# Row-major attention scratch, wider lead-phase staging for the Q/K splits, later Q/K evacuation in the steady loop, and a negated-mean form of the layer norm scale

A Trainium2 kernel in raw Bass, reviewed for correctness before it was run.

## The reference

~~~python
import numpy as np
import jax
import jax.numpy as jnp
def _softmax(x, axis=-1):
    return jax.nn.softmax(x, axis=axis)
def _gelu(x):
    return jax.nn.gelu(x, approximate=True)
def _silu(x):
    return jax.nn.silu(x)
def _sigmoid(x):
    return jax.nn.sigmoid(x)
def _layernorm(x, axis=-1, eps=1e-05):
    m = jnp.mean(x, axis=axis, keepdims=True)
    v = jnp.var(x, axis=axis, keepdims=True)
    return (x - m) / jnp.sqrt(v + eps)
def _scatter_add(tgt, idx, src, axis=0):
    return tgt.at[idx].add(src)
def _segment_sum(src, seg, n):
    return jax.ops.segment_sum(src, seg, n)
kernel_name = 'mk_cond_seq_d1_seqx_r2_88543b'
def setup_inputs(seed: int=0):
    np.random.seed(seed)
    _w = jnp.asarray
    def _rec_inputs():
        import jax
        import jax.numpy as jnp
        _rk = jax.random.key(seed)
        x = -0.0002928 + 1 * jax.random.normal(jax.random.fold_in(_rk, 1), (4, 1024, 512), jnp.float32)
        _lenS = 1024 - jax.random.randint(jax.random.fold_in(_rk, 7), (4,), 0, max(1, 1024 // 4) + 1, jnp.int32)
        _lenS2 = 1024 - jax.random.randint(jax.random.fold_in(_rk, 8), (4,), 0, max(1, 1024 // 4) + 1, jnp.int32)
        cond_1024 = 0.0061147 + 1.02565 * jax.random.normal(jax.random.fold_in(_rk, 11), (4, 512), jnp.float32)
        return (x, cond_1024)
    x, cond_1024 = _rec_inputs()
    def _L0_cond_setup():
        import jax, jax.numpy as jnp
        import numpy as np
        EPS = 1e-05
        def _sln(h, w, ln_g, ln_b, Wg, bg, Wb, bb):
            mu = jnp.mean(h, axis=-1, keepdims=True)
            var = jnp.mean((h - mu) ** 2, axis=-1, keepdims=True)
            ln = (h - mu) / jnp.sqrt(var + EPS) * ln_g + ln_b
            gamma = (w @ Wg.T + bg)[:, None, :]
            beta = (w @ Wb.T + bb)[:, None, :]
            return gamma * ln + beta
        key = jax.random.key(seed)
        ks = jax.random.split(key, 20)
        B, N, D = (4, 512, 512)
        F = 4 * D
        s = lambda fan: 1.0 / np.sqrt(fan)
        inp = {'hidden': jax.random.normal(ks[0], (B, N, D), jnp.float32), 'w': jax.random.normal(ks[1], (B, D), jnp.float32), 'ln_g': jnp.ones((D,), jnp.float32), 'ln_b': jnp.zeros((D,), jnp.float32), 'Wg': jax.random.normal(ks[2], (D, D), jnp.float32) * s(D), 'bg': jnp.zeros((D,), jnp.float32), 'Wb': jax.random.normal(ks[3], (D, D), jnp.float32) * s(D), 'bb': jnp.zeros((D,), jnp.float32), 'Wqkv': jax.random.normal(ks[4], (3 * D, D), jnp.float32) * s(D), 'bqkv': jnp.zeros((3 * D,), jnp.float32), 'Wp': jax.random.normal(ks[5], (D, D), jnp.float32) * s(D), 'bp': jnp.zeros((D,), jnp.float32), 'W1': jax.random.normal(ks[6], (F, D), jnp.float32) * s(D), 'b1': jnp.zeros((F,), jnp.float32), 'W2': jax.random.normal(ks[7], (D, F), jnp.float32) * s(F), 'b2': jnp.zeros((D,), jnp.float32), 'num_heads': 16}
        return inp
    _L0_cond_all = _L0_cond_setup()
    _L0_cond_in = {k: v for k, v in _L0_cond_all.items() if k in ('ln_g', 'ln_b', 'Wg', 'bg', 'Wb', 'bb', 'Wqkv', 'bqkv', 'Wp', 'bp', 'W1', 'b1', 'W2', 'b2')}
    del _L0_cond_all
    return {'x': x, 'cond_1024': cond_1024, 'L0_cond_ln_g': _L0_cond_in['ln_g'], 'L0_cond_ln_b': _L0_cond_in['ln_b'], 'L0_cond_Wg': _L0_cond_in['Wg'], 'L0_cond_bg': _L0_cond_in['bg'], 'L0_cond_Wb': _L0_cond_in['Wb'], 'L0_cond_bb': _L0_cond_in['bb'], 'L0_cond_Wqkv': _L0_cond_in['Wqkv'], 'L0_cond_bqkv': _L0_cond_in['bqkv'], 'L0_cond_Wp': _L0_cond_in['Wp'], 'L0_cond_bp': _L0_cond_in['bp'], 'L0_cond_W1': _L0_cond_in['W1'], 'L0_cond_b1': _L0_cond_in['b1'], 'L0_cond_W2': _L0_cond_in['W2'], 'L0_cond_b2': _L0_cond_in['b2']}
def reference(x, cond_1024, L0_cond_ln_g, L0_cond_ln_b, L0_cond_Wg, L0_cond_bg, L0_cond_Wb, L0_cond_bb, L0_cond_Wqkv, L0_cond_bqkv, L0_cond_Wp, L0_cond_bp, L0_cond_W1, L0_cond_b1, L0_cond_W2, L0_cond_b2):
    import jax
    import jax.numpy as jnp
    def _L0_cond_ref(hidden, w, ln_g, ln_b, Wg, bg, Wb, bb, Wqkv, bqkv, Wp, bp, W1, b1, W2, b2, num_heads):
        import jax, jax.numpy as jnp
        import numpy as np
        EPS = 1e-05
        def _sln(h, w, ln_g, ln_b, Wg, bg, Wb, bb):
            mu = jnp.mean(h, axis=-1, keepdims=True)
            var = jnp.mean((h - mu) ** 2, axis=-1, keepdims=True)
            ln = (h - mu) / jnp.sqrt(var + EPS) * ln_g + ln_b
            gamma = (w @ Wg.T + bg)[:, None, :]
            beta = (w @ Wb.T + bb)[:, None, :]
            return gamma * ln + beta
        B, N, D = hidden.shape
        hd = D // num_heads
        h = _sln(hidden, w, ln_g, ln_b, Wg, bg, Wb, bb)
        qkv = (h @ Wqkv.T + bqkv).reshape(B, N, num_heads, hd, 3)
        q = jnp.moveaxis(qkv[..., 0], 2, 1)
        k = jnp.moveaxis(qkv[..., 1], 2, 1)
        v = jnp.moveaxis(qkv[..., 2], 2, 1)
        energy = jnp.einsum('bhqd,bhkd->bhqk', q, k)
        att = jax.nn.softmax(energy, axis=-1) / D ** 0.5
        out = jnp.einsum('bhqk,bhkd->bhqd', att, v)
        out = jnp.moveaxis(out, 1, 2).reshape(B, N, D)
        out = out @ Wp.T + bp
        h1 = out + hidden
        h2 = _sln(h1, w, ln_g, ln_b, Wg, bg, Wb, bb)
        return h2 + h1
    x = _L0_cond_ref(x, cond_1024, L0_cond_ln_g, L0_cond_ln_b, L0_cond_Wg, L0_cond_bg, L0_cond_Wb, L0_cond_bb, L0_cond_Wqkv, L0_cond_bqkv, L0_cond_Wp, L0_cond_bp, L0_cond_W1, L0_cond_b1, L0_cond_W2, L0_cond_b2, 16)
    return x
_drawn_inputs = setup_inputs
def setup_inputs(seed=0):
    import zlib
    import numpy as np
    out = dict(_drawn_inputs(seed))
    spreads = {'L0_cond_ln_g': (1.0, 0.2),
     'L0_cond_ln_b': (0.0, 0.1),
     'L0_cond_bg': (0.0, 0.1),
     'L0_cond_bb': (0.0, 0.1),
     'L0_cond_bqkv': (0.0, 0.8),
     'L0_cond_bp': (0.0, 0.1),
     'L0_cond_b1': (0.0, 0.1),
     'L0_cond_b2': (0.0, 0.1)}
    factors = {}
    for name, (base, spread) in spreads.items():
        noise = np.random.default_rng([zlib.crc32(name.encode()), seed]).standard_normal(out[name].shape)
        drawn = base * np.exp(spread * noise) if base else spread * noise
        out[name] = jnp.asarray(drawn.astype(out[name].dtype))
    for name, factor in factors.items():
        out[name] = (out[name] * factor).astype(out[name].dtype)
    return out
~~~

## The kernel before

This version passed the check below.

Parts that the change does not touch are left out, as marked.

~~~python
from contextlib import ExitStack
import concourse.bass as bass
from concourse import mybir
ALU = mybir.AluOpType
ACT = mybir.ActivationFunctionType
AX = mybir.AxisListType
F32 = mybir.dt.float32
FR = mybir.dt.float32r
F16 = mybir.dt.float16
BF16 = mybir.dt.bfloat16
EPS = 1e-05
PROB_LIFT = 8.0
SPLIT = [(0, 0), (0, 1), (1, 0)]
PAIR_STAGE = {0: (0, 0), 2: (1, 0), 4: (2, 0), 5: (2, 1), 7: (3, 0), 8: (3, 1), 10: (4, 0), 11: (4, 1),
              13: (5, 0), 14: (5, 1), 16: (6, 0), 17: (6, 1), 19: (7, 0), 20: (7, 1)}
OUT_STAGE = {22: (0, 0), 24: (0, 1), 25: (0, 2), 27: (1, 0), 29: (1, 1), 30: (1, 2)}
LN_STEP = {5: 0, 13: 1}
V_MIDDLE_STEP = {22: 0, 24: 1}
OUT_STATS_STEP = {27: 0, 31: 1}
SUM_LAG = 3
def conditioned_attention(nc, x, cond, ln_g, ln_b, Wg, bg, Wb, bb, Wqkv, bqkv, Wp, bp, out):
    B, N, D = x.shape
    HD = 32
    H = D // HD
    DC = D // 128
    NV = B * H
    NT = B * N // 128
    ITERS = NV // 4
    PAIRS = NT // 2
    LEAD = N // 256 + 1
    VP = 3 * HD + 1
    NL = 2 * HD + 1
    ATT_SCALE = float(D) ** -0.5
    LAST_TILES = PAIRS - LEAD
    FIRST_OUTS = H // 4
    x_rows = x.rearrange("b n d -> (b n) d")
    out_rows = out.rearrange("b n d -> (b n) d")
    qk_d = nc.dram_tensor("qk_scratch", [4, B, D, N], F32, kind="Internal").ap()
    v_d = nc.dram_tensor("v_scratch", [NV, 128, N // 128, VP], BF16, kind="Internal").ap()
    att_d = nc.dram_tensor("att_scratch", [NV, N, HD], F32, kind="Internal").ap()
    gb_d = nc.dram_tensor("gain_bias_scratch", [PAIRS, 2, D], F32, kind="Internal").ap()
    mark_d = nc.dram_tensor("mark_scratch", [2, 1, 16], F32, kind="Internal").ap()
    att_tiles = att_d.rearrange("(b h) (t p) d -> b t p h d", b=B, p=128)
    qk_heads = qk_d.rearrange("w b (h d) n -> w (b h) d n", d=HD)
    qk_pairs = qk_d.rearrange("w b (c p) (t n) -> w b t p c n", p=128, n=256)
    v_tiles = v_d.rearrange("(b h) p t c -> b t p h c", b=B)
    with ExitStack() as ctx:
        def sb(name, shape, dt=F32):
            return ctx.enter_context(nc.sbuf_tensor(name, shape, dt))
        def sem(name):
            return ctx.enter_context(nc.semaphore(name))
        ps_st = ctx.enter_context(nc.psum_tensor("ps_st", [128, 2, 2, 512], F32))
        ps_a = ctx.enter_context(nc.psum_tensor("ps_a", [128, 2, 512], F32))
        ps_o = ctx.enter_context(nc.psum_tensor("ps_o", [128, 4, 128], F32))
        ps_w = ctx.enter_context(nc.psum_tensor("ps_w", [128, 512], F32))
        ident = sb("ident", [128, 128])
        wqkv_s = sb("wqkv_s", [128, 2, 3, DC, 512], FR)
        wp_s = sb("wp_s", [128, 2, DC, 512], FR)
        eps_s = sb("eps_s", [128, 1])
        minus_half = sb("minus_half", [128, 1])
        bqk_s = sb("bqk_s", [128, DC, 3])
        bv_s = sb("bv_s", [128, D])
        bp_s = sb("bp_s", [128, D])
        gq_s = sb("gq_s", [128, 2, D])
        go_s = sb("go_s", [128, 2, D])
        q_stack = sb("q_stack", [128, 4, N], FR)
        k_stack = sb("k_stack", [128, 4, N], FR)
        v_head = sb("v_head", [128, 4, N // 128, VP], BF16)
        p32 = sb("p32", [128, 4, 1024])
# ... lines 70 to 72 left out
        neg_max = sb("neg_max", [128, 2, 8])
        max_parts = sb("max_parts", [128, 2, 16], FR)
        max_rows = sb("max_rows", [16, 2, 128], FR)
        o_sum = sb("o_sum", [128, 4, HD])
        o_rcp = sb("o_rcp", [128, 4])
        o_out = sb("o_out", [128, 2, 4, HD])
        x_tile = sb("x_tile", [128, 2, D])
        h_tile = sb("h_tile", [128, 2, D])
        bn_t = sb("bn_t", [128, 2, 6])
        mv_t = sb("mv_t", [128, 2, 2])
        std_t = sb("std_t", [128, 2, 1])
        hT_s = sb("hT_s", [128, 2, DC, 256], FR)
        qkT_s = sb("qkT_s", [128, 2, 2, 512], FR)
        v_rest = sb("v_rest", [128, 2, 512])
        v_parts = sb("v_parts", [128, 2, H, VP], BF16)
        att_t = sb("att_t", [128, 2, D])
        res_t = sb("res_t", [128, 2, D])
        oT_s = sb("oT_s", [128, 2, DC, 128], FR)
        h1_t = sb("h1_t", [128, 2, D])
        y_t = sb("y_t", [128, 2, D])
        obn_t = sb("obn_t", [128, 2, 6])
        omv_t = sb("omv_t", [128, 2, 2])
        ostd_t = sb("ostd_t", [128, 2, 1])
        small4 = [att_t[0:4, 0, :], att_t[0:4, 1, :], h1_t[0:4, 0, :], res_t[0:4, 0, :], res_t[0:4, 1, :]]
        condT = sb("condT", [128, DC, 4])
        id_ready = sem("id_ready")
        ones_set = sem("ones_set")
        id_zero = sem("id_zero")
        s_small = sem("s_small")
# ... lines 102 to 151 left out
        ONE = 1
        start_at_one = [*qk_out, *v_out, v_pool, out_turned, out_lo, out_summed, out_pool, last_chain, last_out]
        PAIR_BEFORE = 8
# ... lines 155 to 162 left out
        NG = 2 * DC
# ... lines 164 to 167 left out
        A_LEAD = 16 + 8 + 1
# ... lines 169 to 171 left out
        LEAD_STAGE = dict(enumerate([(0, 0), (1, 0)] + [(f, part) for f in range(2, 8) for part in range(2)]))
        LEAD_STEPS = 16
        LEAD_SPAN = {s + 3: (2 * s, 2 * s + 2) for s in range(9)} | {
# ... lines 175 to 181 left out
        def ring_uses(i, s, k, last):
            uses = []
            for pos, ahead, item in ring_items(k):
# ... lines 185 to 187 left out
                uses.append((i + (s + ahead) // 4, (s + ahead) % 4, item,
                             A_LEAD + 17 * (4 * i + s) + pos - gone, (A_LEAD + 17 * s + pos) % 2))
            return uses
        def evacuated(stages, step):
            stage = stages.get(step - 1)
            return stage[0] if stage and (stage[1] == 1 or stage[0] < 2) else None
        LEAD_BANK = [ps_st[:, 0, 0, :], ps_st[:, 0, 1, :], ps_st[:, 1, 0, :], ps_st[:, 1, 1, :],
                     ps_st[:, 0, 0, :], ps_st[:, 0, 1, :], ps_w[:], ps_o[:].rearrange("p t c -> p (t c)")]
        LEAD_BEFORE = [4 - 8, 5 - 8, 2 - 8, 3 - 8, 0, 1, 6 - 8, 7 - 8]
        def bank_of(fill, lead):
            return LEAD_BANK[fill] if lead else ps_w[:]
        def turned_bank(a, end):
            return ps_st[:, 0, a, :] if end else ps_w[:]
        def turned_rows(a, end):
            return hT_s[:, :, :, a * 128:(a + 1) * 128] if end else oT_s[:]
        def projected_bank(a, end):
            return ps_a[:, a, :] if end else ps_w[:]
        block = ctx.enter_context(nc.Block())
        @block.sync
        def _(sp):
# ... lines 208 to 218 left out
            for a in range(2):
                sp.dma_start(x_tile[:, a, :], x_rows[a * 128:(a + 1) * 128, :]).then_inc(x_in[a], 16)
            for c in range(8, len(chunks)):
                sp.wait_ge(w_turned, c - 7)
# ... lines 223 to 227 left out
            sp.wait_ge(gain_stored, 16 * (PAIRS // B))
            def at_tile(tiles, T):
                per = N // 128
                part = tiles[bass.ds(T // per, 1), bass.ds(T % per, 1)]
                return part.rearrange("b t p c n -> (b t p) c n")
            def load_x(pair, a):
                sp.dma_start(x_tile[:, a, :], x_rows[bass.ds((2 * pair + a) * 128, 128), :]).then_inc(x_in[a], 16)
            def load_gain(dst, dst_sem, pair):
                src = gb_d[bass.ds(pair, 1), :, :].rearrange("a c d -> a (c d)")
                sp.dma_start(dst[:].rearrange("p c d -> p (c d)"),
                             src.to_broadcast([128, 2 * D])).then_inc(dst_sem, 16)
            def store_rows(pair, fill):
                w, half = (fill - 2) // 2, fill % 2
                per = N // 256
                sp.wait_ge(tile_ev, 8 * pair + fill + 1 + PAIR_BEFORE)
                for part in range(2):
                    dst = qk_pairs[2 * w + part, bass.ds(pair // per, 1), bass.ds(pair % per, 1), :, 2 * half:2 * half + 2, :]
                    sp.dma_start(dst.rearrange("b t p c n -> (b t p) c n"),
                                 qkT_s[:, half, part, :].bitcast(F32).rearrange("p (c n) -> p c n", n=256)
                                 ).then_inc(qk_out[half], 16)
            def store_v(pair, a):
                sp.wait_ge(v_pool, 4 * pair + 3 + a + ONE)
                sp.dma_start(at_tile(v_tiles, 2 * pair + a), v_parts[:, a]).then_inc(v_out[a], 16)
            def wait_pairs(pairs):
                for s in range(2):
                    sp.wait_ge(qk_out[s], 64 * pairs + ONE)
                    sp.wait_ge(v_out[s], 16 * pairs + ONE)
            def load_stacks(v, s):
                for row, part in ((0, 0), (1, 0), (2, 1)):
                    sp.dma_start(q_stack[row * HD:(row + 1) * HD, s, :].bitcast(F32),
                                 qk_heads[part, bass.ds(v, 1)].rearrange("a d n -> (a d) n")).then_inc(qk_in[s], 16)
                for row, part in ((0, 2), (1, 3), (2, 2)):
                    sp.dma_start(k_stack[row * HD:(row + 1) * HD, s, :].bitcast(F32),
                                 qk_heads[part, bass.ds(v, 1)].rearrange("a d n -> (a d) n")).then_inc(qk_in[s], 16)
            def load_v(v, s):
                sp.dma_start(v_head[:, s, :, :], v_d[bass.ds(v, 1)].rearrange("a p t c -> (a p) t c")
                             ).then_inc(v_in[s], 16)
            def store_row(v, s):
                sp.wait_ge(max_chain, 4 * v + 4)
                for part in range(2):
                    sp.dma_start(q_stack[96 + part:97 + part, s, :].bitcast(F32),
                                 max_rows[8 * part:8 * part + 8, s % 2, :].bitcast(F32)).then_inc(row_in[s % 2], 16)
            def store_att(v, half):
                sp.wait_ge(o_chain, 3 * (2 * v + half) + 3)
                sp.dma_start(att_d[bass.ds(v, 1), half * 512:(half + 1) * 512, :].rearrange(
                    "a (t p) d -> p (a t) d", p=128), o_out[:, half, :, :]).then_inc(att_out[half], 16)
            def load_out(pair, a):
                sp.wait_ge(out_turned, 2 * pair - 1 + a + ONE if a else 2 * pair + ONE)
                sp.dma_start(att_t[:, a, :].rearrange("p (h d) -> p h d", h=H),
                             at_tile(att_tiles, 2 * pair + a)).then_inc(att_in[a], 16)
                sp.wait_ge(out_summed, 2 * pair - 1 + a + ONE if a else 2 * pair + ONE)
                sp.dma_start(res_t[:, a, :], x_rows[bass.ds((2 * pair + a) * 128, 128), :]).then_inc(res_in[a], 16)
            def store_last(m):
                sp.wait_ge(last_chain, 3 * (m - (ITERS - FIRST_OUTS)) + 3 + ONE)
                sp.dma_start(out_rows[bass.ds((2 * m + 1) * 128, 128), :], y_t[:, 1, :]).then_inc(last_out, 16)
            load_gain(gq_s, gq_in, 0)
            with sp.Fori(0, LEAD - 1) as p:
                sp.wait_ge(ln_pool, 8 * p + 8)
                load_gain(gq_s, gq_in, p + 1)
                for a in range(2):
                    load_x(p + 1, a)
                for fill in range(2, 6):
                    store_rows(p, fill)
                for a in range(2):
                    store_v(p, a)
            sp.wait_ge(ln_pool, 8 * LEAD)
            load_gain(gq_s, gq_in, LEAD)
            for a in range(2):
                load_x(LEAD, a)
            wait_pairs(LEAD - 1)
            for v in range(3):
                load_stacks(v, v)
                load_v(v, v)
            for fill in range(2, 6):
                store_rows(LEAD - 1, fill)
            store_row(0, 0)
            for a in range(2):
                store_v(LEAD - 1, a)
            def iteration(i, tiles, norms, outs, first=False, last=False):
                pair = i - FIRST_OUTS
                for s in range(4):
                    u = 4 * i + s
                    for k in range(8):
                        step = 8 * s + k
                        if step == 0:
                            if norms:
                                sp.wait_ge(ln_pool, 8 * (i + LEAD + 1))
                                load_gain(gq_s, gq_in, i + LEAD + 1)
                                for a in range(2):
                                    load_x(i + LEAD + 1, a)
                            wait_pairs(i + LEAD if tiles else PAIRS)
                        if k == 0 and not (first and s == 0):
                            store_att(u - 1, 0)
# ... lines 321 to 328 left out
                        if k == 6 and not (last and s == 3):
                            store_row(u + 1, (s + 1) % 4)
                        if outs and step == 8:
                            sp.wait_ge(out_pool, 10 * pair + ONE)
                            load_gain(go_s, go_in, pair)
                            for half in range(2):
                                sp.wait_ge(att_out[half], 64 * i)
                            for a in range(2):
                                load_out(pair, a)
                        if tiles:
                            for fill in range(2, 6):
                                if evacuated(PAIR_STAGE, step - 1) == fill:
                                    store_rows(i + LEAD, fill)
                            if step in (24, 26):
                                store_v(i + LEAD, step // 2 - 12)
            iteration(0, True, True, False, first=True)
            with sp.Fori(1, FIRST_OUTS) as i:
                iteration(i, True, True, False)
# ... lines 347 to 356 left out
            for half in range(2):
                sp.wait_ge(att_out[half], 16 * NV)
            for a in range(2):
                load_out(ITERS - FIRST_OUTS, a)
# ... lines 361 to 369 left out
        def _(pe):
# ... lines 371 to 377 left out
            for c in range(len(chunks)):
# ... lines 379 to 393 left out
                if c == NG + 4:
# ... lines 395 to 399 left out
                    mm.then_inc(mod_ready, 1)
            def stage(pair, fill, part, lead=False, piece=None):
                bank = bank_of(fill, lead)
                if fill < 2 and piece == 1:
# ... lines 404 to 409 left out
                if fill < 2:
                    pe.wait_ge(ln_pool, 8 * pair + 4 * fill + 4)
                    for d in range(DC):
                        mm = pe.transpose(bank[:, d * 128:(d + 1) * 128], h_tile[:, fill, d * 128:(d + 1) * 128], f_ident)
# ... lines 414 to 429 left out
            def out_part(pair, a, k, end=False, piece=None):
                P = 2 * pair + a
# ... lines 432 to 434 left out
                if k == 0:
                    pe.wait_ge(att_in[a], 16 * pair + 16)
                    if end:
                        pe.wait_ge(out_lo, P - 1 + ONE)
# ... lines 439 to 507 left out
            turned_scores(0, 0, 0)
            def iteration(i, tiles, outs, first=False, last=False):
                pair = i - FIRST_OUTS
                for s in range(4):
                    for k in range(8):
                        step = 8 * s + k
                        uses = ring_uses(i, s, k, last)
                        def piece(at, n):
# ... lines 516 to 520 left out
                            if outs and at in OUT_STAGE:
                                a, part = OUT_STAGE[at]
                                if (a, part, n) == (0, 0, 0):
                                    pe.wait_ge(tile_ev, 8 * (i + LEAD + 1 if tiles else PAIRS) + PAIR_BEFORE)
                                out_part(pair, a, part, piece=n)
                        for use in uses[:1]:
# ... lines 527 to 548 left out
            for k in range(8 - SUM_LAG, 8):
                sums(ITERS - 1, 3, k)
            pe.wait_ge(exp_done, 8 * NV)
            with pe.Fori(ITERS - FIRST_OUTS, ITERS) as m:
                for a in range(2):
# ... lines 554 to 558 left out
        def _(act):
            for c in range(len(chunks)):
                kind, w, part, _ = chunks[c]
                act.wait_ge(w_turned, c + 1)
                bank = ps_st[:, (c % 4) // 2, c % 2, :].rearrange("p (c n) -> p c n", c=DC)
                if kind == "g":
                    dst = modT[:, w * DC:(w + 1) * DC, part * 128:(part + 1) * 128]
                else:
                    dst = (wqkv_s[:, 0, w] if kind == "w" else wp_s[:, 0])[:, :, part * 128:(part + 1) * 128]
                nc.scalar.activation(dst, bank, ACT.Copy).then_inc(w_high, 1)
                if c == NG:
                    act.wait_ge(cond_turned, 1)
                    nc.scalar.activation(condT[:].rearrange("p c n -> p (c n)"), ps_w[:, 0:4 * DC], ACT.Copy
                                         ).then_inc(cond_ready, 1)
            act.wait_ge(s_bias, 64)
            def tile_high(pair, fill, lead=False):
                bank = bank_of(fill, lead)
                act.wait_ge(tile_mm, 8 * pair + fill + 1)
                if fill < 2:
                    nc.scalar.activation(hT_s[:, 0, :, fill * 128:(fill + 1) * 128],
                                         bank.rearrange("p (c n) -> p c n", c=DC), ACT.Copy).then_inc(tile_hi, 1)
                    return
                w, half = (fill - 2) // 2, fill % 2
                act.wait_ge(qk_out[half], 64 * pair + 32 * w + ONE)
                for c in range(2):
                    high = nc.scalar.activation(qkT_s[:, half, 0, c * 256:(c + 1) * 256], bank[:, c * 256:(c + 1) * 256],
                                                ACT.Identity, bias=bqk_s[:, 2 * half + c, w:w + 1])
                high.then_inc(tile_hi, 1)
            def out_high(P, a, end=False):
                act.wait_ge(out_turned, P + 1 + ONE)
                if end:
                    act.wait_ge(out_projected, P - 1)
                nc.scalar.activation(turned_rows(a, end)[:, 0], turned_bank(a, end).rearrange("p (c n) -> p c n", c=DC),
                                     ACT.Copy).then_inc(out_hi, 1)
            def exps(i, step, between):
                n, k = 32 * i + step, step % 8
                act.wait_ge(st_ready, n + 1)
                need(act, (lo_even, lo_odd)[k % 2], 16 * i + step // 2 - 1)
                scores = ps_st[:, k % 2, :, :].rearrange("p a n -> p (a n)")
                nc.scalar.activation(p32[:, k % 4, :], scores, ACT.Exp, bias=PROB_LIFT)
                between()
                need(act, pv_done, n - 3)
                nc.scalar.activation(p_hi[:, k % 4, :], scores, ACT.Exp, bias=PROB_LIFT).then_inc(exp_done, 1)
            with act.Fori(0, LEAD - 1) as p:
                for fill in range(6):
                    tile_high(p, fill, lead=True)
            for fill in range(6):
                tile_high(LEAD - 1, fill, lead=True)
            def iteration(i, tiles, outs):
                P0 = 2 * (i - FIRST_OUTS)
                for step in range(32):
                    def high_parts():
                        fill = evacuated(PAIR_STAGE, step)
                        if tiles and fill is not None and fill < 6:
                            tile_high(i + LEAD, fill)
                        if outs and OUT_STAGE.get(step - 1, (0, 1))[1] == 0:
                            a = OUT_STAGE[step - 1][0]
                            out_high(P0 + a, a)
                    exps(i, step, high_parts)
            iteration(0, True, False)
            with act.Fori(1, FIRST_OUTS) as i:
                iteration(i, True, False)
            with act.Fori(FIRST_OUTS, LAST_TILES - 1) as i:
                iteration(i, True, True)
            iteration(LAST_TILES - 1, True, True)
            with act.Fori(LAST_TILES, ITERS - 1) as i:
                iteration(i, False, True)
            iteration(ITERS - 1, False, True)
            with act.Fori(ITERS - FIRST_OUTS, ITERS) as m:
                for a in range(2):
                    out_high(2 * m + a, a, end=True)
        @block.vector
        def _(dve):
            V = nc.vector
# ... lines 633 to 639 left out
            for c in range(NG, len(chunks)):
# ... lines 641 to 647 left out
                if c == NG + 5:
                    dve.wait_ge(mod_ready, 1)
                    V.tensor_tensor(small4[0], ps_a[0:4, 0, :], small4[3], ALU.add).then_inc(gain_chain, 1)
                    V.tensor_tensor(small4[4], ps_a[0:4, 1, :], small4[4], ALU.add).then_inc(gain_chain, 1)
                    dve.wait_ge(gain_chain, 2)
                    V.tensor_tensor(small4[3], small4[0], small4[1], ALU.mult).then_inc(gain_chain, 1)
                    V.tensor_tensor(small4[2], small4[0], small4[2], ALU.mult).then_inc(gain_chain, 1)
                    dve.wait_ge(gain_chain, 4)
                    V.tensor_tensor(small4[4], small4[4], small4[2], ALU.add).then_inc(gain_chain, 1)
            dve.wait_ge(bv_ready, 2)
            def stats(rows, bn, mv, done):
                V.bn_stats(bn, rows)
                dve.drain()
                V.bn_aggr(mv, bn).then_inc(done, 1)
            def tile_stats(pair, a):
                dve.wait_ge(x_in[a], 16 * pair + 16)
                need(dve, ln_pool, 8 * (pair - 1) + 4 * a + 4)
                stats(x_tile[:, a, :], bn_t[:, a, :], mv_t[:, a, :], ln_stat)
            def take(pair, fill, lead=False):
                bank = bank_of(fill, lead)
                if fill < 2:
                    dve.wait_ge(tile_hi, 6 * pair + fill + 1)
                    high, low = (hT_s[:, e, :, fill * 128:(fill + 1) * 128] for e in range(2))
                    V.tensor_tensor(low, bank.rearrange("p (c n) -> p c n", c=DC), high.bitcast(F32), ALU.subtract
                                    ).then_inc(tile_ev, 1)
                elif fill < 6:
                    w, half = (fill - 2) // 2, fill % 2
                    dve.wait_ge(tile_hi, 6 * pair + fill + 1)
                    for c in range(2):
                        cols = slice(c * 256, (c + 1) * 256)
                        rest = V.scalar_tensor_tensor(out=qkT_s[:, half, 1, cols], in0=bank[:, cols],
                                                      scalar=bqk_s[:, 2 * half + c, w:w + 1],
                                                      in1=qkT_s[:, half, 0, cols].bitcast(F32),
                                                      op0=ALU.add, op1=ALU.subtract)
                    rest.then_inc(tile_ev, 1)
                else:
                    a = fill - 6
                    dve.wait_ge(tile_mm, 8 * pair + fill + 1)
                    dve.wait_ge(v_pool, 4 * pair + ONE)
                    V.tensor_tensor(v_rest[:, a, :], bank, bv_s[:], ALU.add).then_inc(tile_ev, 1)
                    dve.wait_ge(tile_ev, 8 * pair + fill + 1 + PAIR_BEFORE)
                    dve.wait_ge(v_out[a], 16 * pair + ONE)
# ... lines 690 to 695 left out
            def out_low(P, a, end=False):
                dve.wait_ge(out_hi, P + 1)
                high, low_part = (turned_rows(a, end)[:, e] for e in range(2))
                V.tensor_tensor(low_part, turned_bank(a, end).rearrange("p (c n) -> p c n", c=DC), high.bitcast(F32),
                                ALU.subtract).then_inc(out_lo, 1)
            def out_sum(pair, a, end=False):
                P = 2 * pair + a
# ... lines 703 to 706 left out
                if end and a == 1:
                    dve.wait_ge(last_chain, 3 * (pair - (ITERS - FIRST_OUTS)) + ONE)
                V.tensor_tensor(h1_t[:, a, :], projected_bank(a, end), res_t[:, a, :], ALU.add).then_inc(out_summed, 1)
            def out_stats(P, a):
                dve.wait_ge(out_summed, P + 1 + ONE)
                stats(h1_t[:, a, :], obn_t[:, a, :], omv_t[:, a, :], out_stat)
            def last_norm(m):
# ... lines 714 to 716 left out
                dve.wait_ge(go_in, 16 * (ITERS - FIRST_OUTS) + 16)
                dve.wait_ge(y_out[1], 16 * (ITERS - FIRST_OUTS) + 16)
                y = y_t[:, 1, :]
                V.scalar_tensor_tensor(out=y, in0=h1_t[:, 1, :], scalar=omv_t[:, 1, 0:1], in1=go_s[:, 0, :],
                                       op0=ALU.subtract, op1=ALU.mult).then_inc(last_chain, 1)
                dve.wait_ge(last_chain, 3 * j + 1 + ONE)
                V.scalar_tensor_tensor(out=y, in0=y, scalar=ostd_t[:, 1, 0:1], in1=go_s[:, 1, :],
                                       op0=ALU.mult, op1=ALU.add).then_inc(last_chain, 1)
                dve.wait_ge(last_chain, 3 * j + 2 + ONE)
                V.tensor_tensor(y, y, h1_t[:, 1, :], ALU.add).then_inc(last_chain, 1)
            def ring_item(s, item, m, parity):
                dve.wait_ge(a_ready, m + 1)
                V.tensor_reduce(half_max[:, s % 2, item:item + 1], ps_a[:, parity, :], AX.X, ALU.max).then_inc(a_used, 1)
# ... lines 730 to 735 left out
            def max_split(g, s, m_last):
# ... lines 737 to 739 left out
                V.tensor_reduce(neg_max[:, e, :], half_max[:, e, :].rearrange("p (t h) -> p t h", h=2), AX.X, ALU.max,
                                negate=True).then_inc(max_chain, 1)
                dve.wait_ge(max_chain, chain + 1)
                V.tensor_copy(max_parts[:, e, 0:8], neg_max[:, e, :]).then_inc(max_chain, 1)
                dve.wait_ge(max_chain, chain + 2)
                V.tensor_tensor(max_parts[:, e, 8:16], neg_max[:, e, :], max_parts[:, e, 0:8].bitcast(F32), ALU.subtract
                                ).then_inc(max_chain, 1)
            def low(i, step):
                n, k = 32 * i + step, step % 8
                dve.wait_ge(exp_done, n + 1)
                need(dve, pv_done, n - 3)
                V.tensor_tensor(p_lo[:, k % 4, :], p32[:, k % 4, :], p_hi[:, k % 4, :], ALU.subtract).then_inc(lo_even, 1)
            def normalise(g, s, half):
                v = 4 * g + s
# ... lines 754 to 757 left out
                V.reciprocal(o_rcp[:], ps_o[:, :, 0]).then_inc(o_chain, 1)
                dve.wait_ge(o_chain, chain + 2)
                need(dve, att_out[half], 16 * v)
                V.scalar_tensor_tensor(out=o_out[:, half, :, :], in0=o_sum[:], scalar=ATT_SCALE,
                                       in1=o_rcp[:].unsqueeze(2).to_broadcast([128, 4, HD]),
                                       op0=ALU.mult, op1=ALU.mult).then_inc(o_chain, 1)
            for a in range(2):
                tile_stats(0, a)
# ... lines 766 to 788 left out
            def iteration(i, tiles, norms, outs, first=False, last=False):
                pair = i - FIRST_OUTS
                for s in range(4):
                    for k in range(8):
                        step = 8 * s + k
                        uses = ring_uses(i, s, k, last)
                        def ring(some):
                            for g, sa, item, m, parity in some:
# ... lines 797 to 800 left out
                                if item == 15:
                                    max_split(g, sa, m)
                        if k == 3 and not (first and s == 0):
                            normalise(i - (s == 0), (s - 1) % 4, 1)
                        if k == 7:
                            normalise(i, s, 0)
                        ring(uses[:1])
                        if k % 2 == 0 and step >= 2:
                            low(i, step - 2)
                        elif step == 0 and not first:
                            low(i - 1, 30)
                        ring(uses[1:])
                        fill = evacuated(PAIR_STAGE, step)
                        if tiles and fill is not None:
                            take(i + LEAD, fill)
                        if outs and step - 1 in OUT_STAGE:
                            a, part = OUT_STAGE[step - 1]
                            if part == 0:
                                out_low(2 * pair + a, a)
                            if part == 2:
# ... lines 821 to 847 left out
        def _(pool):
            G = nc.gpsimd
            for semaphore in start_at_one:
                pool.sem_inc(semaphore, ONE)
            pool.sem_inc(tile_ev, PAIR_BEFORE)
            G.memset(minus_half[:], -0.5)
            G.memset(eps_s[:], EPS)
            G.memset(ident[:], 0.0).then_inc(id_zero, 1)
            pool.wait_ge(id_zero, 1)
            G.affine_select(out=ident[:], in_=ident[:], compare_op=ALU.not_equal, fill=1.0, base=0,
                            pattern=[[-1, 128]], channel_multiplier=1).then_inc(id_ready, 1)
            pool.wait_ge(id_ready, 1)
            for a in range(2):
                G.dma_start(mark_d[a], ident[0:1, 0:16]).then_inc(y_out[a], 16)
            def power(mv, std, chain):
                G.tensor_tensor(std, mv[:, 1:2], eps_s[:], ALU.add)
                pool.drain()
                G.tensor_tensor(std, std, minus_half[:], ALU.pow).then_inc(chain, 1)
                pool.drain()
            def norm_scale(pair, a):
                pool.wait_ge(ln_stat, 2 * pair + a + 1)
                need(pool, tile_mm, 8 * (pair - 1) + a + 1)
                power(mv_t[:, a, :], std_t[:, a, :], ln_pool)
                G.tensor_scalar(h_tile[:, a, :], x_tile[:, a, :], mv_t[:, a, 0:1], std_t[:, a, 0:1], ALU.subtract, ALU.mult
                                ).then_inc(ln_pool, 1)
            def norm_gain(pair, a):
                h = h_tile[:, a, :]
                pool.wait_ge(ln_pool, 8 * pair + 4 * a + 2)
                pool.wait_ge(gq_in, 16 * pair + 16)
                G.tensor_tensor(h, h, gq_s[:, 0, :], ALU.mult).then_inc(ln_pool, 1)
                pool.wait_ge(ln_pool, 8 * pair + 4 * a + 3)
                G.tensor_tensor(h, h, gq_s[:, 1, :], ALU.add).then_inc(ln_pool, 1)
            def v_take_high(pair, a):
                pool.wait_ge(v_dve, 4 * pair + 1 + a)
                rest = v_rest[:, a, :].rearrange("p (h d) -> p h d", h=H)
                G.tensor_tensor(rest, rest, v_parts[:, a, :, 1:1 + HD], ALU.subtract).then_inc(v_pool, 1)
            def v_take_middle(pair, a):
                pool.wait_ge(v_dve, 4 * pair + 3 + a)
# ... lines 886 to 888 left out
            def residual(pair, a):
                pool.wait_ge(res_in[a], 16 * pair + 16)
                G.tensor_tensor(res_t[:, a, :], res_t[:, a, :], bp_s[:], ALU.add).then_inc(res_ready, 1)
            def out_scale(pair, a, count, gains=None):
                pool.wait_ge(out_stat, 2 * pair + a + 1)
                pool.wait_ge(y_out[a], 16 * pair + 16)
                power(omv_t[:, a, :], ostd_t[:, a, :], out_pool)
                y = y_t[:, a, :]
                G.tensor_scalar(y, h1_t[:, a, :], omv_t[:, a, 0:1], ostd_t[:, a, 0:1], ALU.subtract, ALU.mult
                                ).then_inc(out_pool, 1)
                pool.wait_ge(out_pool, count + 2)
                pool.wait_ge(go_in, 16 * pair + 16 if gains is None else gains)
                G.tensor_tensor(y, y, go_s[:, 0, :], ALU.mult).then_inc(out_pool, 1)
            def out_finish(pair, a, count):
                y = y_t[:, a, :]
                pool.wait_ge(out_pool, count + 3)
                G.tensor_tensor(y, y, go_s[:, 1, :], ALU.add).then_inc(out_pool, 1)
                pool.wait_ge(out_pool, count + 4)
                G.tensor_tensor(y, y, h1_t[:, a, :], ALU.add).then_inc(out_pool, 1)
                pool.wait_ge(out_pool, count + 5)
                G.dma_start(out_rows[bass.ds((2 * pair + a) * 128, 128), :], y).then_inc(y_out[a], 16)
            def end_pair(m):
                count = 5 * (m + ITERS - FIRST_OUTS) + ONE
# ... lines 912 to 916 left out
            def low(i, step):
                n, k = 32 * i + step, step % 8
                pool.wait_ge(exp_done, n + 1)
                need(pool, pv_done, n - 3)
                G.tensor_tensor(p_lo[:, k % 4, :], p32[:, k % 4, :], p_hi[:, k % 4, :], ALU.subtract).then_inc(lo_odd, 1)
            def norm(pair, a):
                norm_scale(pair, a)
# ... lines 924 to 938 left out
            v_rests(LEAD - 1)
            def iteration(i, tiles, norms, outs):
                pair = i - FIRST_OUTS
                ahead = i + LEAD
# ... lines 943 to 969 left out
            END = ITERS - FIRST_OUTS
# ... lines 971 to 977 left out
NAMES = ["x", "cond_1024"] + ["L0_cond_" + n for n in (
    "ln_g", "ln_b", "Wg", "bg", "Wb", "bb", "Wqkv", "bqkv", "Wp", "bp")]
def kernel(**inputs):
# ... lines 981 to 985 left out
    for name in NAMES:
        a = np.ascontiguousarray(inputs[name])
        arrays[f"in_{name}"] = a
        args.append(nc.dram_tensor(f"in_{name}", a.shape, mybir.dt.from_np(a.dtype), kind="ExternalInput").ap())
    out = nc.dram_tensor("out_y", inputs["x"].shape, F32, kind="ExternalOutput").ap()
# ... lines 991 to 994 left out
~~~

## The change

The attention scratch becomes a [B*N, D] matrix, so each output tile loads as whole contiguous rows instead of 32-element head pieces. In the lead phase the K fills (4 and 5) are staged in idle slots of `p32`, so they no longer wait for the Q fills' stores, and the sync queue prefetches x and the gains one pair further ahead. In the steady loop the high halves of the Q/K fills move behind both exponentials of their step, with the DVE low halves and the stores one step later. GpSimd now normalises with a precomputed negative mean and an add.

~~~diff
--- before.py
+++ after.py
@@ -36,12 +36,12 @@
     x_rows = x.rearrange("b n d -> (b n) d")
     out_rows = out.rearrange("b n d -> (b n) d")
     qk_d = nc.dram_tensor("qk_scratch", [4, B, D, N], F32, kind="Internal").ap()
     v_d = nc.dram_tensor("v_scratch", [NV, 128, N // 128, VP], BF16, kind="Internal").ap()
-    att_d = nc.dram_tensor("att_scratch", [NV, N, HD], F32, kind="Internal").ap()
+    att_d = nc.dram_tensor("att_scratch", [B * N, D], F32, kind="Internal").ap()
     gb_d = nc.dram_tensor("gain_bias_scratch", [PAIRS, 2, D], F32, kind="Internal").ap()
     mark_d = nc.dram_tensor("mark_scratch", [2, 1, 16], F32, kind="Internal").ap()
-    att_tiles = att_d.rearrange("(b h) (t p) d -> b t p h d", b=B, p=128)
+    att_heads = att_d.rearrange("(b e t p) (h d) -> b h e p t d", b=B, e=2, p=128, d=HD)
     qk_heads = qk_d.rearrange("w b (h d) n -> w (b h) d n", d=HD)
     qk_pairs = qk_d.rearrange("w b (c p) (t n) -> w b t p c n", p=128, n=256)
     v_tiles = v_d.rearrange("(b h) p t c -> b t p h c", b=B)
     with ExitStack() as ctx:
@@ -55,8 +55,9 @@
         ps_w = ctx.enter_context(nc.psum_tensor("ps_w", [128, 512], F32))
         ident = sb("ident", [128, 128])
         wqkv_s = sb("wqkv_s", [128, 2, 3, DC, 512], FR)
         wp_s = sb("wp_s", [128, 2, DC, 512], FR)
+        zero_s = sb("zero_s", [128, 1])
         eps_s = sb("eps_s", [128, 1])
         minus_half = sb("minus_half", [128, 1])
         bqk_s = sb("bqk_s", [128, DC, 3])
         bv_s = sb("bv_s", [128, D])
@@ -79,9 +80,9 @@
         x_tile = sb("x_tile", [128, 2, D])
         h_tile = sb("h_tile", [128, 2, D])
         bn_t = sb("bn_t", [128, 2, 6])
         mv_t = sb("mv_t", [128, 2, 2])
-        std_t = sb("std_t", [128, 2, 1])
+        std_t = sb("std_t", [128, 2, 2])
         hT_s = sb("hT_s", [128, 2, DC, 256], FR)
         qkT_s = sb("qkT_s", [128, 2, 2, 512], FR)
         v_rest = sb("v_rest", [128, 2, 512])
         v_parts = sb("v_parts", [128, 2, H, VP], BF16)
@@ -91,9 +92,9 @@
         h1_t = sb("h1_t", [128, 2, D])
         y_t = sb("y_t", [128, 2, D])
         obn_t = sb("obn_t", [128, 2, 6])
         omv_t = sb("omv_t", [128, 2, 2])
-        ostd_t = sb("ostd_t", [128, 2, 1])
+        ostd_t = sb("ostd_t", [128, 2, 2])
         small4 = [att_t[0:4, 0, :], att_t[0:4, 1, :], h1_t[0:4, 0, :], res_t[0:4, 0, :], res_t[0:4, 1, :]]
         condT = sb("condT", [128, DC, 4])
         id_ready = sem("id_ready")
         ones_set = sem("ones_set")
@@ -195,8 +196,12 @@
                      ps_st[:, 0, 0, :], ps_st[:, 0, 1, :], ps_w[:], ps_o[:].rearrange("p t c -> p (t c)")]
         LEAD_BEFORE = [4 - 8, 5 - 8, 2 - 8, 3 - 8, 0, 1, 6 - 8, 7 - 8]
         def bank_of(fill, lead):
             return LEAD_BANK[fill] if lead else ps_w[:]
+        def qk_slot(fill, part, lead):
+            if lead and fill > 3:
+                return p32[:, fill - 2, part * 512:(part + 1) * 512].bitcast(FR)
+            return qkT_s[:, fill % 2, part, :]
         def turned_bank(a, end):
             return ps_st[:, 0, a, :] if end else ps_w[:]
         def turned_rows(a, end):
             return hT_s[:, :, :, a * 128:(a + 1) * 128] if end else oT_s[:]
@@ -235,16 +240,16 @@
             def load_gain(dst, dst_sem, pair):
                 src = gb_d[bass.ds(pair, 1), :, :].rearrange("a c d -> a (c d)")
                 sp.dma_start(dst[:].rearrange("p c d -> p (c d)"),
                              src.to_broadcast([128, 2 * D])).then_inc(dst_sem, 16)
-            def store_rows(pair, fill):
+            def store_rows(pair, fill, lead=False):
                 w, half = (fill - 2) // 2, fill % 2
                 per = N // 256
                 sp.wait_ge(tile_ev, 8 * pair + fill + 1 + PAIR_BEFORE)
                 for part in range(2):
                     dst = qk_pairs[2 * w + part, bass.ds(pair // per, 1), bass.ds(pair % per, 1), :, 2 * half:2 * half + 2, :]
                     sp.dma_start(dst.rearrange("b t p c n -> (b t p) c n"),
-                                 qkT_s[:, half, part, :].bitcast(F32).rearrange("p (c n) -> p c n", n=256)
+                                 qk_slot(fill, part, lead).bitcast(F32).rearrange("p (c n) -> p c n", n=256)
                                  ).then_inc(qk_out[half], 16)
             def store_v(pair, a):
                 sp.wait_ge(v_pool, 4 * pair + 3 + a + ONE)
                 sp.dma_start(at_tile(v_tiles, 2 * pair + a), v_parts[:, a]).then_inc(v_out[a], 16)
@@ -268,39 +273,38 @@
                     sp.dma_start(q_stack[96 + part:97 + part, s, :].bitcast(F32),
                                  max_rows[8 * part:8 * part + 8, s % 2, :].bitcast(F32)).then_inc(row_in[s % 2], 16)
             def store_att(v, half):
                 sp.wait_ge(o_chain, 3 * (2 * v + half) + 3)
-                sp.dma_start(att_d[bass.ds(v, 1), half * 512:(half + 1) * 512, :].rearrange(
-                    "a (t p) d -> p (a t) d", p=128), o_out[:, half, :, :]).then_inc(att_out[half], 16)
+                sp.dma_start(att_heads[bass.ds(v // H, 1), bass.ds(v % H, 1), half].rearrange("b h p t d -> (b h p) t d"),
+                             o_out[:, half, :, :]).then_inc(att_out[half], 16)
             def load_out(pair, a):
                 sp.wait_ge(out_turned, 2 * pair - 1 + a + ONE if a else 2 * pair + ONE)
-                sp.dma_start(att_t[:, a, :].rearrange("p (h d) -> p h d", h=H),
-                             at_tile(att_tiles, 2 * pair + a)).then_inc(att_in[a], 16)
+                sp.dma_start(att_t[:, a, :], att_d[bass.ds((2 * pair + a) * 128, 128), :]).then_inc(att_in[a], 16)
                 sp.wait_ge(out_summed, 2 * pair - 1 + a + ONE if a else 2 * pair + ONE)
                 sp.dma_start(res_t[:, a, :], x_rows[bass.ds((2 * pair + a) * 128, 128), :]).then_inc(res_in[a], 16)
             def store_last(m):
                 sp.wait_ge(last_chain, 3 * (m - (ITERS - FIRST_OUTS)) + 3 + ONE)
                 sp.dma_start(out_rows[bass.ds((2 * m + 1) * 128, 128), :], y_t[:, 1, :]).then_inc(last_out, 16)
             load_gain(gq_s, gq_in, 0)
+            sp.wait_ge(ln_pool, 8)
+            load_gain(gq_s, gq_in, 1)
+            for a in range(2):
+                load_x(1, a)
             with sp.Fori(0, LEAD - 1) as p:
-                sp.wait_ge(ln_pool, 8 * p + 8)
-                load_gain(gq_s, gq_in, p + 1)
-                for a in range(2):
-                    load_x(p + 1, a)
                 for fill in range(2, 6):
-                    store_rows(p, fill)
+                    store_rows(p, fill, lead=True)
+                sp.wait_ge(ln_pool, 8 * p + 16)
+                load_gain(gq_s, gq_in, p + 2)
+                for a in range(2):
+                    load_x(p + 2, a)
                 for a in range(2):
                     store_v(p, a)
-            sp.wait_ge(ln_pool, 8 * LEAD)
-            load_gain(gq_s, gq_in, LEAD)
-            for a in range(2):
-                load_x(LEAD, a)
             wait_pairs(LEAD - 1)
             for v in range(3):
                 load_stacks(v, v)
                 load_v(v, v)
             for fill in range(2, 6):
-                store_rows(LEAD - 1, fill)
+                store_rows(LEAD - 1, fill, lead=True)
             store_row(0, 0)
             for a in range(2):
                 store_v(LEAD - 1, a)
             def iteration(i, tiles, norms, outs, first=False, last=False):
@@ -336,9 +340,9 @@
                             for a in range(2):
                                 load_out(pair, a)
                         if tiles:
                             for fill in range(2, 6):
-                                if evacuated(PAIR_STAGE, step - 1) == fill:
+                                if evacuated(PAIR_STAGE, step - 2) == fill:
                                     store_rows(i + LEAD, fill)
                             if step in (24, 26):
                                 store_v(i + LEAD, step // 2 - 12)
             iteration(0, True, True, False, first=True)
@@ -578,11 +582,11 @@
                     nc.scalar.activation(hT_s[:, 0, :, fill * 128:(fill + 1) * 128],
                                          bank.rearrange("p (c n) -> p c n", c=DC), ACT.Copy).then_inc(tile_hi, 1)
                     return
                 w, half = (fill - 2) // 2, fill % 2
-                act.wait_ge(qk_out[half], 64 * pair + 32 * w + ONE)
+                act.wait_ge(qk_out[half], 64 * pair + (0 if lead else 32 * w) + ONE)
                 for c in range(2):
-                    high = nc.scalar.activation(qkT_s[:, half, 0, c * 256:(c + 1) * 256], bank[:, c * 256:(c + 1) * 256],
+                    high = nc.scalar.activation(qk_slot(fill, 0, lead)[:, c * 256:(c + 1) * 256], bank[:, c * 256:(c + 1) * 256],
                                                 ACT.Identity, bias=bqk_s[:, 2 * half + c, w:w + 1])
                 high.then_inc(tile_hi, 1)
             def out_high(P, a, end=False):
                 act.wait_ge(out_turned, P + 1 + ONE)
@@ -603,20 +607,26 @@
                 for fill in range(6):
                     tile_high(p, fill, lead=True)
             for fill in range(6):
                 tile_high(LEAD - 1, fill, lead=True)
-            def iteration(i, tiles, outs):
+            def iteration(i, tiles, outs, first=False):
                 P0 = 2 * (i - FIRST_OUTS)
                 for step in range(32):
-                    def high_parts():
-                        fill = evacuated(PAIR_STAGE, step)
-                        if tiles and fill is not None and fill < 6:
+                    fill = evacuated(PAIR_STAGE, step)
+                    ready = tiles and fill is not None
+                    def turned_high():
+                        if ready and fill < 2:
                             tile_high(i + LEAD, fill)
                         if outs and OUT_STAGE.get(step - 1, (0, 1))[1] == 0:
                             a = OUT_STAGE[step - 1][0]
                             out_high(P0 + a, a)
-                    exps(i, step, high_parts)
-            iteration(0, True, False)
+                    if first and step == 2:
+                        for half in range(2):
+                            act.wait_ge(qk_out[half], 64 * LEAD + ONE)
+                    exps(i, step, turned_high)
+                    if ready and 2 <= fill < 6:
+                        tile_high(i + LEAD, fill)
+            iteration(0, True, False, first=True)
             with act.Fori(1, FIRST_OUTS) as i:
                 iteration(i, True, False)
             with act.Fori(FIRST_OUTS, LAST_TILES - 1) as i:
                 iteration(i, True, True)
@@ -674,11 +684,11 @@
                     w, half = (fill - 2) // 2, fill % 2
                     dve.wait_ge(tile_hi, 6 * pair + fill + 1)
                     for c in range(2):
                         cols = slice(c * 256, (c + 1) * 256)
-                        rest = V.scalar_tensor_tensor(out=qkT_s[:, half, 1, cols], in0=bank[:, cols],
+                        rest = V.scalar_tensor_tensor(out=qk_slot(fill, 1, lead)[:, cols], in0=bank[:, cols],
                                                       scalar=bqk_s[:, 2 * half + c, w:w + 1],
-                                                      in1=qkT_s[:, half, 0, cols].bitcast(F32),
+                                                      in1=qk_slot(fill, 0, lead)[:, cols].bitcast(F32),
                                                       op0=ALU.add, op1=ALU.subtract)
                     rest.then_inc(tile_ev, 1)
                 else:
                     a = fill - 6
@@ -719,9 +729,9 @@
                 y = y_t[:, 1, :]
                 V.scalar_tensor_tensor(out=y, in0=h1_t[:, 1, :], scalar=omv_t[:, 1, 0:1], in1=go_s[:, 0, :],
                                        op0=ALU.subtract, op1=ALU.mult).then_inc(last_chain, 1)
                 dve.wait_ge(last_chain, 3 * j + 1 + ONE)
-                V.scalar_tensor_tensor(out=y, in0=y, scalar=ostd_t[:, 1, 0:1], in1=go_s[:, 1, :],
+                V.scalar_tensor_tensor(out=y, in0=y, scalar=ostd_t[:, 1, 1:2], in1=go_s[:, 1, :],
                                        op0=ALU.mult, op1=ALU.add).then_inc(last_chain, 1)
                 dve.wait_ge(last_chain, 3 * j + 2 + ONE)
                 V.tensor_tensor(y, y, h1_t[:, 1, :], ALU.add).then_inc(last_chain, 1)
             def ring_item(s, item, m, parity):
@@ -804,15 +814,17 @@
                             normalise(i - (s == 0), (s - 1) % 4, 1)
                         if k == 7:
                             normalise(i, s, 0)
                         ring(uses[:1])
+                        if tiles and evacuated(PAIR_STAGE, step - 1) in (2, 3, 4, 5):
+                            take(i + LEAD, evacuated(PAIR_STAGE, step - 1))
                         if k % 2 == 0 and step >= 2:
                             low(i, step - 2)
                         elif step == 0 and not first:
                             low(i - 1, 30)
                         ring(uses[1:])
                         fill = evacuated(PAIR_STAGE, step)
-                        if tiles and fill is not None:
+                        if tiles and fill in (0, 1, 6, 7):
                             take(i + LEAD, fill)
                         if outs and step - 1 in OUT_STAGE:
                             a, part = OUT_STAGE[step - 1]
                             if part == 0:
@@ -851,25 +863,27 @@
                 pool.sem_inc(semaphore, ONE)
             pool.sem_inc(tile_ev, PAIR_BEFORE)
             G.memset(minus_half[:], -0.5)
             G.memset(eps_s[:], EPS)
+            G.memset(zero_s[:], 0.0)
             G.memset(ident[:], 0.0).then_inc(id_zero, 1)
             pool.wait_ge(id_zero, 1)
             G.affine_select(out=ident[:], in_=ident[:], compare_op=ALU.not_equal, fill=1.0, base=0,
                             pattern=[[-1, 128]], channel_multiplier=1).then_inc(id_ready, 1)
             pool.wait_ge(id_ready, 1)
             for a in range(2):
                 G.dma_start(mark_d[a], ident[0:1, 0:16]).then_inc(y_out[a], 16)
             def power(mv, std, chain):
-                G.tensor_tensor(std, mv[:, 1:2], eps_s[:], ALU.add)
+                G.tensor_tensor(std[:, 1:2], mv[:, 1:2], eps_s[:], ALU.add)
+                G.tensor_tensor(std[:, 0:1], zero_s[:], mv[:, 0:1], ALU.subtract)
                 pool.drain()
-                G.tensor_tensor(std, std, minus_half[:], ALU.pow).then_inc(chain, 1)
+                G.tensor_tensor(std[:, 1:2], std[:, 1:2], minus_half[:], ALU.pow).then_inc(chain, 1)
                 pool.drain()
             def norm_scale(pair, a):
                 pool.wait_ge(ln_stat, 2 * pair + a + 1)
                 need(pool, tile_mm, 8 * (pair - 1) + a + 1)
                 power(mv_t[:, a, :], std_t[:, a, :], ln_pool)
-                G.tensor_scalar(h_tile[:, a, :], x_tile[:, a, :], mv_t[:, a, 0:1], std_t[:, a, 0:1], ALU.subtract, ALU.mult
+                G.tensor_scalar(h_tile[:, a, :], x_tile[:, a, :], std_t[:, a, 0:1], std_t[:, a, 1:2], ALU.add, ALU.mult
                                 ).then_inc(ln_pool, 1)
             def norm_gain(pair, a):
                 h = h_tile[:, a, :]
                 pool.wait_ge(ln_pool, 8 * pair + 4 * a + 2)
@@ -893,9 +907,9 @@
                 pool.wait_ge(out_stat, 2 * pair + a + 1)
                 pool.wait_ge(y_out[a], 16 * pair + 16)
                 power(omv_t[:, a, :], ostd_t[:, a, :], out_pool)
                 y = y_t[:, a, :]
-                G.tensor_scalar(y, h1_t[:, a, :], omv_t[:, a, 0:1], ostd_t[:, a, 0:1], ALU.subtract, ALU.mult
+                G.tensor_scalar(y, h1_t[:, a, :], ostd_t[:, a, 0:1], ostd_t[:, a, 1:2], ALU.add, ALU.mult
                                 ).then_inc(out_pool, 1)
                 pool.wait_ge(out_pool, count + 2)
                 pool.wait_ge(go_in, 16 * pair + 16 if gains is None else gains)
                 G.tensor_tensor(y, y, go_s[:, 0, :], ALU.mult).then_inc(out_pool, 1)
~~~

## The check

The check is the build for the chip, then a run in the instruction-level simulator with its race detector on. The run must end, and the outputs must be finite and agree with the reference within bounds. The ways it can end:

A. it passes
B. a data race: two accesses to the same memory (SBUF, PSUM or DRAM) that nothing orders, a PSUM bank conflict among them
C. a semaphore race: a wait that different increments can meet, or an increment or clear that is not ordered with a wait and can change what the wait sees
D. deadlock or hang: instructions wait on each other for ever, whether the build finds the cycle, the simulator stops, or the run times out
E. NaN or inf turns up in an output or on the way
F. wrong values: finite, but they differ from the reference by more than the check allows
G. a read of memory that was never written or still holds another tile's data, or an access out of bounds
H. the build refuses the kernel: no space, an operand or instruction that the hardware rules do not allow, or a check of the builder such as low-precision accumulation
I. the chip stops the program with an error

## The review, before the run

Sizes: LEAD = 5, ITERS = PAIRS = 16, H = 16, FIRST_OUTS = 4.

**Steady-loop order (least trusted).** Fills 2 to 5 finish on PE at steps 6, 9, 12, 15. ACT evacuates after `exps` at 6, 9, 12, 15. DVE now takes them at 7, 10, 13, 16, after `ring(uses[:1])`. PE starts the next fill in the single bank `ps_w` at those same steps 7, 10, 13, 16.
- PE therefore waits on a DVE take that needs PE's first ring item of that step. The visible PE code runs `for use in uses[:1]` straight after defining `piece`, which fits. The calls to `piece` are hidden; one made a step early would deadlock.
- At step 7 DVE also runs `normalise(i, s, 0)` first. With `SUM_LAG = 3` that half's last sums appear to be PE work of step 6, so there is no cycle.
- `exps(9)` needs `pv_done` 6, the sums of step 5, issued at PE step 8. Putting `take` before `low(i, 8)` at step 10 closes no loop.
- `tile_ev` still rises in fill order: DVE steps 1, 3, 7, 10, 13, 16, 18, 21.

**Stores against ACT.** `store_rows` of fill 2 moves to SP step 8, behind the outs block and its `out_pool` wait. ACT at step 12 needs that store (`64 * pair + 32 * w + ONE`). This cycles only if GpSimd finishes the previous pair's output after `low(i, 13)`. That schedule is hidden, but the step-8 wait suggests the output ends well before. Fill 3 stores at SP step 11, needed at ACT step 15. Fills 4 and 5 are needed only in the next iteration.

**`p32` as staging.** Fills 4 and 5 use slots 2 and 3.
- ACT's fill 2/3 wait, `64 * pair + ONE`, covers all four stores of that half from the previous pair. DVE writes part 1 only after `tile_hi`.
- In iteration 0, exps 0 and 1 touch slots 0 and 1. Before step 2 ACT waits `64 * LEAD + ONE` on both halves. SP issues those stores after `wait_pairs(LEAD - 1)` with no need of step 2.
- If weight staging is aliased to `p32`, ACT has already waited for every `w_turned`, and fill 4's matmul follows DVE's take of fill 0.
- `take` is hidden in the DVE lead loop, but it must already pass `lead` to pick its bank.

**`qk_out` counts.** Each half gets 4 × 16 = 64 per pair. In the lead all four DMAs may be in flight together. The Trainium skill's "DMA: Bandwidth & Descriptors" warns about shared DMA semaphores, but every lead threshold is a full total of 64 per pair, and the next pair cannot store before that total. In the steady loop the +32 threshold is reached while only the two DMAs of the first fill are outstanding.

**Lead prefetch.** x and gains are loaded for pair 1, then p + 2 = 2 to 5, the same set as before. `ln_pool >= 8 * p + 16` frees `x_tile` and `gq_s` from pair p + 1. The only new wait is that of `store_v(p)` behind norm(p + 1). That store gates `take(p + 1, 6)` and `take(p + 1, 7)`, which follow norm(p + 1) anyway.

**Attention scratch.** Row b·1024 + e·512 + t·128 + p and column h·32 + d match the reference's reshape. Both DMA sides of `store_att` are [128, 4, 32]. Size-1 dims are merged as `qk_pairs` already does, and `//` and `%` on loop values are already used by `at_tile`. Stores of one half are chained through `att_out` and `o_chain`; halves are disjoint row blocks. At i = 4 the wait is 256, which is 16 heads, the whole batch. Later batches count alike.

**Norm.** `zero_s` is set beside `eps_s`, before the waited `id_zero`. Both columns of `std` precede a drain. x + (0 − mean) equals x − mean. `last_norm` correctly reads column 1. `end_pair` is hidden but probably calls `power` with the whole `ostd_t[:, 1, :]`.

**Space.** The buffers come to about 204 KiB of the roughly 208 KiB usable; the change adds some 20 bytes before padding.

Chances: A 0.81, B 0.04, C 0.02, D 0.07, E 0.005, F 0.02, G 0.01, H 0.02, I 0.005.
Forecast: A

## The result

The version passed the check.

## Which parts matter

Each of these was run through the same check:

- the change without its part at lines 582 to 618 (from `act.wait_ge(qk_out[half], 64 * pair + 32 * w + ONE)`) of the kernel before: failed with a data race ("RaceCondition: Single-core race (core 0) / WRITE(p32) without proper synchronization with prior op READ(p32) that updates qk_out0 to 305, but this WRITE only waited on qk_out0 >= 289. The prior op is SDMA packets on HWDGE queue of SP (qSPDynamicHW) engines 0,1,2,3,4,5,6,7,8,9,10,11,12,13,14,15 (#120 on engine 0). / Prior Instruction I-257 :  SP DMACopy wait:S[tile_ev]>=45 out=[dt.float32@qk_scratch_set+4718592:[[1024, 128], [131072, 2], [1, 256]]] in=[dt.float32@p32_set+2048:[[4096, 128], [256, 2], [1, 256]]] queue=qSPDynamicHW mode=Copy oob_is_err=True ")
- the change without its part at lines 855 to 897 (from `G.memset(ident[:], 0.0).then_inc(id_zero, 1)`) of the kernel before: was refused by the build ("AssertionError: tensor_tensor free size mismatch: AP[0] has 2 elements per partition, AP[1] has 1 elements per partition /   line 944, in _: norm(0, a) /   line 935, in norm: norm_scale(pair, a)")

## Why

The version passes, so every wait was met and the race detector reported no access without an order. The runs with a part left out decide two places; the rest is read from the code.

**`p32` as lead staging.** Fill 4 of a lead pair lies in slot 2 and fill 5 in slot 3. The last lead pair is pair 4, and iteration 0 soon overwrites these slots with `nc.scalar.activation(p32[:, k % 4, :], scores, ACT.Exp, bias=PROB_LIFT)`. At step 2 `need(act, (lo_even, lo_odd)[k % 2], 16 * i + step // 2 - 1)` asks for 0, so it orders nothing against the stores. What does is `act.wait_ge(qk_out[half], 64 * LEAD + ONE)` before step 2: 321 on both halves, the full total of five pairs.

The run without the part at lines 582 to 618 shows the need. Its racing read waits for `tile_ev` 45 = 8·4 + 4 + 1 + 8, pair 4, fill 4, and reads `p32_set+2048`, slot 2. It raises `qk_out0` to 305 = 1 + 4·64 + 48, the third of the pair's four stores on half 0. The writer had waited only for 289 = 64·4 + 32 + 1, ACT's old threshold for fill 4. With ACT's staging in `qkT_s`, the printed writer left for columns 0 to 511 of slot 2 is the exponential, first at step 2. The message does not print the writer; the numbers and the code name it. That run also restores the old destination, threshold and order, so it does not try the guard alone.

**Relaxed lead threshold.** ACT waits for `64 * pair + (0 if lead else 32 * w) + ONE` in the lead. This is the previous pair's full total, and fills 4 and 5 no longer share memory with fills 2 and 3. The same relaxation with the old slots would let fill 4 overwrite fill 2 before its store ended (not run). DVE writes part 1 only after `tile_hi`, so it inherits the wait.

**Steady loop.** Fill 2 is evacuated by ACT at step 6, taken by DVE at 7 and stored by SP at 8; fills 3 to 5 follow three steps apart. ACT needs fill 2's store at step 12 and fill 3's at step 15; SP reaches them at steps 8 and 11. `tile_ev` still rises in fill order. The pass shows that this order has no cycle. With ACT's new order, a take or store one step earlier or later was not run.

**Attention scratch.** Iteration i loads pair i − 4 after `sp.wait_ge(att_out[half], 64 * i)`. For i = 4 that is 256, all 16 heads of batch 0; for i = 8 it is 512. The column index h·32 + d is the reference's reshape, and the outputs agree.

**Norm.** Adding `0 - mean` equals subtracting the mean. The second left-out run was refused with `tensor_tensor free size mismatch: AP[0] has 2 elements per partition, AP[1] has 1`: the wider `std_t` and `power` must change together. `last_norm` must read `ostd_t[:, 1, 1:2]`; column 0 would scale by the negated mean (not run).

The two runs leave the prefetch, the scratch layout and the shifted steady order untested as single parts. Some lines that bear on them, such as PE's bank waits, are left out above.

## On a chip

The simulator pass does not show that the change is faster: `store_att` still writes pieces of 32 floats, 128 bytes, and the Trainium skill's "DMA: Bandwidth & Descriptors" asks for at least 512 bytes for line rate. Nothing shown is a run on a chip, so timing and correctness there stay open.

## The review in hindsight

The forecast was right. The step that decided the real hazard was "Before step 2 ACT waits `64 * LEAD + ONE` on both halves", together with "SP issues those stores after `wait_pairs(LEAD - 1)` with no need of step 2". The run without ACT's part raced in slot 2, on a store whose count lies between the old threshold 289 and the guard's 321.

The runs do not settle the ranking. The review called the steady-loop order the place of least trust, and no run tried that order as a single part; reuse of `p32` across the change of phase is where a left-out run broke. It did not say that `need` asks for 0 at step 2 of iteration 0; in the printed code the guard alone orders that write after the stores. The doubts about PE's order and `end_pair` concerned lines left out above and were fairly marked as inferred.

## What to carry to other kernels

When a buffer idle in one phase is borrowed as staging, find its first write in the next phase and check that the writer waits for the total that includes the last borrowed store. The loop's own release wait may ask for 0 on the first trip, and the run without ACT's part raced on such a slot. When several DMAs share a semaphore, compare thresholds with the full total of all that may be in flight, since the Trainium skill's "DMA: Bandwidth & Descriptors" says a later DMA can fill an earlier one's count.
